# Causal attention gated by a routed mixture-of-experts layer, with residual

A Trainium2 kernel in raw Bass, and a series of changes to it. Each change is traced through the code, then its result is given.

The kernel routes tokens to experts, scatters them into `sorted_rows`, and walks 16 head pairs in three loops of `BEFORE`, `WITH` and `AFTER` steps; the middle loop also runs the expert tiles. In each step the tensor engine forms scores, transposes and output products, the scalar engine takes exponentials and copies some score chunks, the vector engine takes maxima and divides, and the sync engine loads heads and stores results. A last loop projects the attention rows, multiplies them by the expert output in `gated` and adds `x` on gpsimd. All order between engines comes from explicit semaphores. Many of these are raised by one full round at the start, so that waits written with `count(it, per, k)` also hold in the first iteration.

## The inputs

The reference program's inputs, by name, type and shape:

~~~text
L0_attn_x: bfloat16 [2, 2048, 256]
L0_attn_W_qkv: bfloat16 [256, 768]
L0_attn_b_qkv: bfloat16 [768]
L0_attn_W_out: bfloat16 [256, 256]
L0_attn_b_out: bfloat16 [256]
L0_ffn_gate_w: float32 [32, 256]
L0_ffn_Wg: float32 [32, 256, 96]
L0_ffn_Wu: float32 [32, 256, 96]
L0_ffn_Wd: float32 [32, 96, 256]
L0_ffn_cWg: float32 [16, 256, 128]
L0_ffn_cWu: float32 [16, 256, 128]
L0_ffn_cWd: float32 [16, 128, 256]
~~~

## The kernel

This version passes the check below. Parts that the changes do not touch are left out, as marked.

~~~python
import concourse.bass as bass
from concourse import mybir
from contextlib import ExitStack
def gated_attention_moe_kernel(
    nc: bass.Bass,
    x: bass.AP,
    w_qkv: bass.AP,
    bias_qk: bass.AP,
    bias_v: bass.AP,
    w_out: bass.AP,
    bias_out: bass.AP,
    gate_wt: bass.AP,
    wg: bass.AP,
    wu: bass.AP,
    wd: bass.AP,
    cwg: bass.AP,
    cwu: bass.AP,
    cwd: bass.AP,
    out: bass.AP,
):
    fp32 = mybir.dt.float32
    bf16 = mybir.dt.bfloat16
    u32 = mybir.dt.uint32
    i32 = mybir.dt.int32
    ALU = mybir.AluOpType
    ACT = mybir.ActivationFunctionType
    AX = mybir.AxisListType
    ds = bass.ds
    P = 128
    TOK, D = x.shape
    NT = TOK // P
    B = 2
    NQ = NT // B
    S = TOK // B
    H, HD = 16, 16
    HG = P // HD
    NG = H // HG
    E, _, IL = wg.shape
    C, _, IS = cwg.shape
    PER_CHUNK = E // C
    K = 4
    KC = D // P
    IT = IL + IS
    SMALL = 0.05
    EPS_BF16 = 1.00135803e-05
    TILES = TOK * K // P + E
    ROWS = (TILES + 2) * P
    PAY = D + 4
    NEG = -1.0e30
    CK = 1024
    V1 = HD + 1
    PAIRS = B * H // 2
    FF = NQ
    BEFORE = 3
    WITH = TILES // FF
    AFTER = PAIRS - BEFORE - WITH
    assert WITH * FF == TILES and FF % 2 == 0 and AFTER > 0
    ACT_UNITS = (5, 7)
    ORDER = list(range(1, NQ, 2)) + list(range(NQ - 2, -1, -2))
    UNITS = [(hh, i) for hh in range(2) for i in ORDER]
    NU = len(UNITS)
    OG = NQ // 2
    def chunks(i):
        n = P * (i + 1)
        return [(a, min(CK, n - a)) for a in range(0, n, CK)]
# ... lines 66 to 68 left out
    CPS = first_chunk[-1]
    by_act = [n == 1 or i in ACT_UNITS for _, i in UNITS for n in range(len(chunks(i)))]
    BY_ACT = sum(by_act)
    def count(it, per, k):
        return it * per + (per + k)
    sorted_rows = nc.dram_tensor("sorted_rows", [ROWS, PAY], bf16, kind="Internal").ap()
    expert_rows = nc.dram_tensor("expert_rows", [TILES * P, D], fp32, kind="Internal").ap()
    qk_dram = nc.dram_tensor("qk_dram", [B * NG, P, 2 * S], bf16, kind="Internal").ap()
    att_dram = nc.dram_tensor("att_dram", [PAIRS, P, NQ * 2 * HD], bf16, kind="Internal").ap()
    ctx = ExitStack()
    with ctx:
        def sb(name, shape, dt):
            return ctx.enter_context(nc.sbuf_tensor(name, shape, dt))
        def pb(name, shape, dt):
            return ctx.enter_context(nc.psum_tensor(name, shape, dt))
        def sem(name):
            return ctx.enter_context(nc.semaphore(name))
# ... lines 86 to 101 left out
        EE = NT * E
# ... lines 103 to 105 left out
        LATE = -(-o_x // D)
# ... lines 107 to 117 left out
        def routed(*shape):
            n = 1
            for m in shape:
                n *= m
            o_small.append(o_small[-1] + n)
            assert o_small[-1] <= (E + C) * D
            return down[:, o_small[-2]:o_small[-1]]
# ... lines 125 to 136 left out
        YC = CK
# ... lines 138 to 157 left out
        gate_split = sb("gate_split", [P, 3, KC * E], bf16)
        iota_i = sb("iota_i", [P, E], i32)
        iota_f = sb("iota_f", [P, E], fp32)
        tile_i = sb("tile_i", [P, 2], i32)
        tile_f = sb("tile_f", [P, 2], fp32)
        mean_b = sb("mean_b", [P, NT], bf16)
# ... lines 164 to 175 left out
        both_b = sb("both_b", [P, K, NT], bf16)
        same = sb("same", [P, NT], fp32)
        tmp_s = sb("tmp_s", [P, NT], fp32)
        cnt_i = sb("cnt_i", [P, E], i32)
        cum = [sb(f"cum{n}", [P, E], fp32) for n in range(2)]
        tiles_of = sb("tiles_of", [P, E], fp32)
        first_row = sb("first_row", [P, E], fp32)
        owner_cmp = sb("owner_cmp", [P, 2, E], fp32)
        owner_f = sb("owner_f", [P, 2], fp32)
        owner_i = sb("owner_i", [P, 2], i32)
        owner_row = sb("owner_row", [1, 2 * P], i32)
        slot = sb("slot", [P, K, NT], u32)
        slot_now = sb("slot_now", [P, NT], u32)
        rows_in = sb("rows_in", [P, 2, PAY], bf16)
        rows_t = sb("rows_t", [P, KC, P], fp32)
        tanh_g = sb("tanh_g", [P, IT], fp32)
        silu_g = sb("silu_g", [P, IT], fp32)
        hidden = sb("hidden", [P, 2, P], fp32)
        hidden_t = sb("hidden_t", [P, 2, P], fp32)
        rows_out = sb("rows_out", [P, 2, D], fp32)
# ... lines 196 to 215 left out
        chosen_ready, ranks_done = sem("chosen_ready"), sem("ranks_done")
        slots_ready, owners_ready, owners_loaded = sem("slots_ready"), sem("owners_ready"), sem("owners_loaded")
        scattered, router_over = sem("scattered"), sem("router_over")
        proj_done, proj_read = sem("proj_done"), sem("proj_read")
# ... lines 220 to 242 left out
        XG = 4
        CONSTS = 6
        TG = CK // P
        NX = NT * KC // TG
        QB = 512
        NP_V = NT // 2
        MADE = 15
        @block.sync
        def _(sp):
# ... lines 252 to 269 left out
                    for half, src in enumerate(pair):
                        sp.dma_start(dst[:, kc, :].rearrange("p (e h i) -> p e h i", e=n, h=2)[:, :, half, :],
                                     src[:, kc * P:(kc + 1) * P, :].rearrange("e p i -> p e i")).then_inc(up_loaded, 16)
            for n in range(B * NG * 2):
                sp.wait_ge(qk_staged, n + 1)
                sp.dma_start(qk_dram[n // 2, :, (n % 2) * S:(n % 2 + 1) * S], stage[n % 2])\
                  .then_inc(qk_stored[n % 2], 16)
            sp.wait_ge(owners_ready, 1)
            for n in range(2):
                sp.dma_start(owner_row[0:1, n * P:(n + 1) * P], owner_i[:, n:n + 1]).then_inc(owners_loaded, 16)
            for n in range(2):
                sp.wait_ge(qk_stored[n], 16 * B * NG)
            sp.dma_start(down_large[0:IL, LATE * D:E * D].rearrange("p (e d) -> p e d", e=E - LATE),
                         wd[LATE:E, :, :].rearrange("e i d -> i e d")).then_inc(down_loaded, 16)
            sp.dma_start(down_small.rearrange("p (e d) -> p e d", e=C),
                         cwd.rearrange("e i d -> i e d")).then_inc(down_loaded, 16)
            heads = qk_dram.rearrange("x (h r) n -> (x h) r n", r=HD)
            def load_head(it, hh):
                for rows, at_ in ((q_head, 0), (k_head, S)):
                    sp.dma_start(rows[hh][0:HD, :],
                                 heads[ds(it * 2 + hh, 1), :, at_:at_ + S].rearrange("a p n -> (a p) n"))\
                      .then_inc(head_loaded[hh], 16)
            def next_head(it, hh):
                sp.wait_ge(scores_done, count(it, CPS, first_chunk[NQ * (hh + 1)]))
                load_head(it + 1, hh)
            def store_outputs(it):
                sp.wait_ge(o_read, count(it, 4, 4))
                sp.dma_start(att_dram[ds(it, 1), :, :].rearrange("a p n -> (a p) n"),
                             att_sb[:, :, :, :, :].rearrange("p a b c d -> p (a b c d)")).then_inc(att_stored, 16)
            sp.sem_inc(att_stored, 16)
            for hh in range(2):
                load_head(0, hh)
            with sp.Fori(0, BEFORE) as it:
                for hh in range(2):
                    next_head(it, hh)
                store_outputs(it)
            sp.wait_ge(router_over, 1)
            sp.dma_start(down_large[0:IL, 0:LATE * D].rearrange("p (e d) -> p e d", e=LATE),
                         wd[0:LATE, :, :].rearrange("e i d -> i e d")).then_inc(down_loaded, 16)
            for par in range(2):
                sp.sem_inc(rows_stored[par], 16)
                sp.dma_start(rows_in[:, par, :], sorted_rows[par * P:(par + 1) * P, :]).then_inc(rows_loaded[par], 16)
            with sp.Fori(BEFORE, BEFORE + WITH) as it:
                for j in range(FF):
                    t = (it - BEFORE) * FF + j
                    sp.wait_ge(hidden_done, t * 2 + 2)
                    sp.dma_start(rows_in[:, j % 2, :], sorted_rows[ds((t + 2) * P, P), :])\
                      .then_inc(rows_loaded[j % 2], 16)
                    sp.wait_ge(rows_copied_out, t + 1)
                    sp.dma_start(expert_rows[ds(t * P, P), :], rows_out[:, j % 2, :])\
                      .then_inc(rows_stored[j % 2], 16)
                    if j == FF // 2:
                        next_head(it, 0)
                next_head(it, 1)
                store_outputs(it)
            for par in range(2):
                sp.wait_ge(rows_loaded[par], 16 * (TILES // 2 + 1))
                sp.wait_ge(rows_stored[par], 16 * (TILES // 2 + 1))
            sp.sem_inc(over, 1)
            half = PAIRS // B
            def load_outputs(b):
                sp.dma_start(att_all[:, b * half:(b + 1) * half, :],
                             att_dram[b * half:(b + 1) * half, :, :].rearrange("m p n -> p m n"))\
                  .then_inc(att_loaded[b], 16)
            sp.wait_ge(att_stored, 16 * (BEFORE + WITH + 1))
            load_outputs(0)
            with sp.Fori(BEFORE + WITH, PAIRS - 1) as it:
                for hh in range(2):
                    next_head(it, hh)
                store_outputs(it)
            store_outputs(PAIRS - 1)
            sp.wait_ge(att_stored, 16 * (PAIRS + 1))
            load_outputs(1)
            for par in range(2):
                sp.sem_inc(out_stored[par], 16)
            with sp.Fori(0, NT // 4) as w:
                for par in range(2):
                    sp.wait_ge(res_done, w * 2 + par + 1)
                    sp.sem_inc(sp_mark, 1)
                    sp.dma_start(x_in[par].rearrange("p (t d) -> p t d", t=2),
                                 x[ds((w * 2 + par) * 2 * P, 2 * P), :].rearrange("(t p) d -> p t d", p=P))\
                      .then_inc(x_again[par], 16)
                for par in range(2):
                    sp.wait_ge(res_done, w * 2 + par + 3)
                    sp.sem_inc(sp_mark, 1)
                    sp.dma_start(out[ds((w * 2 + par) * 2 * P, 2 * P), :].rearrange("(t p) d -> p t d", p=P),
                                 gated[par].rearrange("p (t d) -> p t d", t=2)).then_inc(out_stored[par], 16)
            for par in range(2):
                sp.wait_ge(out_stored[par], 16 * (NT // 4 + 1))
        @block.gpsimd
        def _(pool):
# ... lines 361 to 391 left out
            with pool.Fori(0, K) as k:
                pool.tensor_copy(slot_now[:, :], slot[:, ds(k, 1), :].rearrange("p a t -> p (a t)")).then_inc(pool_step, 1)
                pool.tensor_copy(pay_f[:, :, D // 2:D // 2 + 2],
                                 pay_w[:, ds(k, 1), :, :].rearrange("p a t w -> p (a t) w")).then_inc(pool_step, 1)
                pool.wait_ge(pool_step, k * 2 + 2)
                pool.sem_inc(pool_mark, 1)
                for t in range(NT):
                    pool.indirect_dma_start(sorted_rows, bass.IndirectOffsetOnAxis(ap=slot_now[:, t:t + 1], axis=0),
                                            pay[:, t, :], None).then_inc(scattered, 16)
                pool.wait_ge(scattered, (k + 1) * (16 * NT))
            pool.sem_inc(router_over, 1)
            pool.wait_ge(over, 1)
            for t in range(NT):
                pool.indirect_dma_start(y_all[:, t, :], None, expert_rows,
                                        bass.IndirectOffsetOnAxis(ap=slot[:, 0, t:t + 1], axis=0)).then_inc(gathered, 16)
            with pool.Fori(1, K) as k:
                pool.wait_ge(gathered, k * (16 * NT))
                pool.sem_inc(pool_mark, 1)
                pool.tensor_copy(slot_now[:, :], slot[:, ds(k, 1), :].rearrange("p a t -> p (a t)")).then_inc(pool_step, 1)
                pool.wait_ge(pool_step, k + 2 * K)
                pool.sem_inc(pool_mark, 1)
                for t in range(NT):
                    pool.indirect_dma_start(y_all[:, t, :], None, expert_rows,
                                            bass.IndirectOffsetOnAxis(ap=slot_now[:, t:t + 1], axis=0),
                                            compute_op=ALU.add).then_inc(gathered, 16)
            pool.sem_inc(res_done, 2)
            with pool.Fori(0, NT // 4) as w:
                for par in range(2):
                    pool.wait_ge(x_again[par], (w + 1) * 16)
                    pool.wait_ge(gated_done, w * 2 + par + 3)
                    pool.sem_inc(pool_mark, 1)
                    pool.tensor_tensor(gated[par], gated[par], x_in[par], ALU.add).then_inc(res_done, 1)
        @block.scalar
        def _(act):
            act.wait_ge(var_ready, 1)
            act.activation(std_b[:, :], var_b[:, :], ACT.Sqrt).then_inc(std_ready, 1)
            for n in range(NX):
                act.wait_ge(xt_turned, n + 1)
                act.activation(xnt[:, :, n * 4 * P:(n + 1) * 4 * P],
# ... lines 431 to 442 left out
            for n in range(B * NG * 2):
# ... lines 444 to 446 left out
                    m = NP_V + n * (S // QB) + c
                    act.wait_ge(proj_done, m + 1)
                    act.activation(stage[n % 2][:, c * QB:(c + 1) * QB], proj_bank[m % 2][:, :], ACT.Copy)\
                       .then_inc(proj_read, 1)
                act.wait_ge(proj_read, (n + 1) * (S // QB))
                g, w = (n // 2) % NG, n % 2
                act.activation(stage[n % 2], stage[n % 2], ACT.Identity,
                               bias=bqk_f[:, 2 * g + w:2 * g + w + 1]).then_inc(qk_staged, 1)
            act.sem_inc(exps_done, CPS)
            act.sem_inc(scores_copied, BY_ACT)
            def turned_out(t, ring):
                act.wait_ge(hidden_turned, t + 1)
                act.activation(hidden_t[:, :, :], ps_h.rearrange("p (c t) -> p c t", c=2), ACT.Copy)\
                   .then_inc(hidden_copied, 1)
                tokens_out(t + 1)
            def tokens_out(t):
                act.wait_ge(rows_turned, t + 1)
                act.activation(rows_t[:, :, :], ps_ft.rearrange("p (c t) -> p c t", c=KC), ACT.Copy)\
                   .then_inc(rows_copied, 1)
            def tanh_of_gate(t):
                act.wait_ge(up_done, t + 1)
                act.activation(tanh_g[:, :], ps_f[:, 0:IT], ACT.Tanh, scale=0.5).then_inc(tanh_done, 1)
            def result_out(it, j, t):
                act.wait_ge(down_done, t + 1)
                act.wait_ge(rows_stored[j % 2], ((it - BEFORE) * (FF // 2) + j // 2 + 1) * 16)
                act.activation(rows_out[:, j % 2, :], ps_h, ACT.Copy).then_inc(rows_copied_out, 1)
            def attention_step(it, with_rows):
                for u, (hh, i) in enumerate(UNITS):
                    act.wait_ge(pv_done, count(it, NU, u - 1))
                    for n, (a, w) in enumerate(chunks(i)):
                        c = first_chunk[u] + n
                        act.wait_ge(turned, count(it, CPS, c + 1))
                        act.activation(probs_t[u % 2][:, a:a + w], ps_t[c % 2][:, 0:w], ACT.Exp, scale=HD ** -0.5)\
                           .then_inc(exps_done, 1)
                    for n, (a, w) in enumerate(chunks(UNITS[u + 2][1]) if u + 2 < NU else []):
                        c = first_chunk[u + 2] + n
                        if by_act[c]:
                            act.wait_ge(scores_done, count(it, CPS, c + 1))
                            act.activation(score[(u + 2) % 3][:, a:a + w], ps_s[c % 2][:, 0:w], ACT.Copy)\
                               .then_inc(scores_copied, 1)
                    if with_rows:
                        t = (it - BEFORE) * FF + u // 2
                        if u % 2 == 0:
                            tanh_of_gate(t + 1)
                            result_out(it, u // 2, t)
                        else:
                            turned_out(t + 1, u)
# ... lines 494 to 502 left out
            act.wait_ge(o_read, 4 * PAIRS + 4)
            act.wait_ge(pv_done, NU * PAIRS + NU)
            act.wait_ge(att_loaded[0], 16)
            act.activation(att_rows[:, 0:NQ, :].rearrange("p i (m c) -> p m i c", m=PAIRS // B),
# ... lines 507 to 522 left out
        def _(dve):
            steps = [0]
            def step(ins):
                steps[0] += 1
                ins.then_inc(dve_step, 1)
                dve.wait_ge(dve_step, steps[0])
            def group(*ins):
                for i in ins:
                    steps[0] += 1
                    i.then_inc(dve_step, 1)
                dve.wait_ge(dve_step, steps[0])
# ... lines 534 to 544 left out
            step(dve.tensor_copy(mean_f[:, :], mean_b[:, :]))
            dve.tensor_scalar(var_b[:, :], var_b[:, :], EPS_BF16, None, ALU.add).then_inc(var_ready, 1)
            dve.wait_ge(consts_loaded, 16 * CONSTS)
            for n in range(3):
# ... lines 549 to 612 left out
            step(dve.tensor_scalar(pay_w[:, :, :, 0], pair_w[:, :, :], 0.5, None, ALU.mult))
            step(dve.tensor_scalar(pay_w[:, :, :, 1], both_b[:, :, :], 0.5 * SMALL, None, ALU.mult))
            dve.wait_ge(ranks_done, 1)
            ranks = ps_s[0][:, :].rearrange("p (t e) -> p t e", t=NT)
# ... lines 617 to 620 left out
            while gap < NT:
# ... lines 622 to 624 left out
                gap *= 2
            step(dve.tensor_scalar(cnt_i[:, :], src[:, NT - 1, :], float(P - 1), None, ALU.add))
            step(dve.tensor_scalar(cnt_i[:, :], cnt_i[:, :], P.bit_length() - 1, None, ALU.logical_shift_right))
            step(dve.tensor_copy(tiles_of[:, :], cnt_i[:, :]))
            step(dve.tensor_copy(cum[0][:, :], tiles_of[:, :]))
# ... lines 630 to 636 left out
            step(dve.tensor_tensor(first_row[:, :], a[:, :], tiles_of[:, :], ALU.subtract))
            step(dve.tensor_scalar(first_row[:, :], first_row[:, :], float(P), None, ALU.mult))
            step(dve.tensor_tensor(dst, src, totals, ALU.subtract))
            step(dve.tensor_tensor(dst, dst, ranks, ALU.add))
            step(dve.tensor_tensor(dst, dst, first_row[:, :].unsqueeze(1).to_broadcast([P, NT, E]), ALU.add))
            for k in range(K):
                step(dve.tensor_tensor(r_a, hot[k], dst, ALU.mult))
                step(dve.tensor_reduce(slot_f[:, k, :], r_a, AX.X, ALU.add))
            dve.tensor_copy(slot[:, :, :], slot_f[:, :, :]).then_inc(slots_ready, 1)
            step(dve.tensor_tensor(owner_cmp[:, :, :], a[:, :].unsqueeze(1).to_broadcast([P, 2, E]),
                                   tile_f[:, :].unsqueeze(2).to_broadcast([P, 2, E]), ALU.is_le))
            step(dve.tensor_reduce(owner_f[:, :], owner_cmp[:, :, :], AX.X, ALU.add))
            dve.tensor_scalar(owner_i[:, :], owner_f[:, :], float(E - 1), None, ALU.min).then_inc(owners_ready, 1)
            dve.sem_inc(rounded, CPS)
            dve.sem_inc(max_taken, NU)
            dve.sem_inc(o_read, 4)
            dve.wait_ge(proj_done, NP_V + B * NG * 2 * (S // QB))
            dve.wait_ge(v_biased, 2 * NP_V)
            def round_chunk(it, u, n):
                a, w = chunks(UNITS[u][1])[n]
                c = first_chunk[u] + n
                if n:
                    dve.wait_ge(rounded, count(it, CPS, c))
                rows = score[u % 3][:, a:a + w]
                if by_act[c]:
                    dve.wait_ge(scores_copied, count(it, BY_ACT, sum(by_act[:c + 1])))
                    src = rows
                else:
                    dve.wait_ge(scores_done, count(it, CPS, c + 1))
                    src = ps_s[c % 2][:, 0:w]
                if n == 0:
                    v = u - 3 if u >= 3 else [NU - 2, NU - 1, NU - 3][u]
                    dve.wait_ge(turned, count(it, CPS, first_chunk[v + 1] - (0 if u >= 3 else CPS)))
                dve.tensor_scalar(rows, src, 1.0, None if n == 0 else top[:, u % 4, 0:1], ALU.mult, ALU.max,
                                  accum_out=top[:, u % 4, n:n + 1]).then_inc(rounded, 1)
            def subtract_max(it, u):
                w = P * (UNITS[u][1] + 1)
                n = len(chunks(UNITS[u][1]))
                dve.wait_ge(rounded, count(it, CPS, first_chunk[u + 1]))
                dve.tensor_scalar(score[u % 3][:, 0:w], score[u % 3][:, 0:w], top[:, u % 4, n - 1:n], None,
                                  ALU.subtract).then_inc(max_taken, 1)
            def divide(it, g):
                dve.wait_ge(pv_done, count(it, NU, (g + 1) * OG))
                if g == 0:
                    dve.wait_ge(att_stored, it * 16 + 16)
                hh, par = g // 2, UNITS[g * OG][1] % 2
                o = ps_o[:, 0:OG * V1].rearrange("p (i v) -> p i v", i=OG)
                dve.reciprocal(inv_sum[:, g % 2, :], o[:, :, HD]).then_inc(inv_done, 1)
                dve.wait_ge(inv_done, it * 4 + g + 1)
                dve.tensor_tensor(att_sb[:, :, par, hh, :], o[:, :, 0:HD],
                                  inv_sum[:, g % 2, :].unsqueeze(2).to_broadcast([P, OG, HD]), ALU.mult)\
                   .then_inc(o_read, 1)
            def hidden_columns(t, ring):
                dve.wait_ge(tanh_done, t + 1)
                dve.scalar_tensor_tensor(silu_g[:, :], tanh_g[:, :], 1.0, ps_f[:, 0:IT], ALU.add, ALU.mult)\
                   .then_inc(silu_done, 1)
                dve.wait_ge(silu_done, t + 1)
                w = rows_in[:, ring, D:PAY].bitcast(fp32)
                dve.scalar_tensor_tensor(hidden[:, 0, 0:IL], silu_g[:, 0:IL], w[:, 0:1], ps_f[:, IT:IT + IL],
                                         ALU.mult, ALU.mult).then_inc(hidden_done, 1)
                dve.scalar_tensor_tensor(hidden[:, 1, 0:IS], silu_g[:, IL:IT], w[:, 1:2], ps_f[:, IT + IL:2 * IT],
                                         ALU.mult, ALU.mult).then_inc(hidden_done, 1)
            def attention_step(it, with_rows):
                round_chunk(it, 0, 0)
                subtract_max(it, 0)
                for u in range(NU):
                    if u + 1 < NU:
                        for n in range(len(chunks(UNITS[u + 1][1]))):
                            round_chunk(it, u + 1, n)
                        subtract_max(it, u + 1)
                    if with_rows and u % 2 == 1:
                        j = u // 2 + 1
                        hidden_columns((it - BEFORE) * FF + j, j % 2)
                    if u and u % OG == 0:
                        divide(it, u // OG - 1)
                divide(it, 3)
            with dve.Fori(0, BEFORE) as it:
                attention_step(it, False)
            hidden_columns(0, 0)
            with dve.Fori(BEFORE, BEFORE + WITH) as it:
                attention_step(it, True)
            with dve.Fori(BEFORE + WITH, PAIRS) as it:
                attention_step(it, False)
            dve.wait_ge(att_loaded[1], 16)
            dve.wait_ge(pv_done, NU * PAIRS + NU)
            dve.tensor_copy(att_rows[:, NQ:NT, :].rearrange("p i (m c) -> p m i c", m=PAIRS // B),
                            att_all[:, PAIRS // B:PAIRS, :].rearrange("p m (i c) -> p m i c", i=NQ))\
               .then_inc(att_sorted[1], 1)
            for n in range(NT * D // YC):
                dve.wait_ge(y_tanh_done, n + 1)
                y = y_flat[:, n * YC:(n + 1) * YC]
                dve.scalar_tensor_tensor(y, y_tanh[n % 2], 1.0, y, ALU.add, ALU.mult).then_inc(y_silu_done, 1)
            dve.wait_ge(y_silu_done, NT * D // YC)
            dve.sem_inc(s_biased_done, 2)
            dve.sem_inc(gated_done, 2)
            with dve.Fori(0, NT // 4) as w:
                for par in range(2):
                    dve.wait_ge(s_rounded, w * 2 + par + 1)
                    dve.wait_ge(gated_done, w * 2 + par + 1)
                    dve.tensor_tensor(s_biased[par].rearrange("p (t d) -> p t d", t=2),
                                      s_round[par].rearrange("p (t d) -> p t d", t=2),
                                      bo_sb[:, :].unsqueeze(1).to_broadcast([P, 2, D]), ALU.add).then_inc(s_biased_done, 1)
                for par in range(2):
                    dve.wait_ge(s_biased_done, w * 2 + par + 3)
                    dve.wait_ge(out_stored[par], w * 16 + 16)
                    dve.scalar_tensor_tensor(gated[par], y_flat[:, ds((w * 2 + par) * 2 * D, 2 * D)], 0.5, s_biased[par],
                                             ALU.mult, ALU.mult).then_inc(gated_done, 1)
        @block.tensor
        def _(pe):
# ... lines 746 to 801 left out
            def scores(it, u, n):
                hh, i = UNITS[u]
                a, w = chunks(i)[n]
                c = first_chunk[u] + n
                if i == ORDER[0] and n == 0:
                    pe.wait_ge(head_loaded[hh], it * 32 + 32)
                if by_act[(c - 2) % CPS]:
                    pe.wait_ge(scores_copied, count(it, BY_ACT, sum(by_act[:c - 1]) if c >= 2 else
                                                    sum(by_act[:CPS + c - 1]) - BY_ACT))
                else:
                    pe.wait_ge(rounded, count(it, CPS, c - 1))
                for s in range(0, w, 512):
                    e = min(512, w - s)
                    last = a + s + e == P * (i + 1)
                    mm = pe.matmul(ps_s[c % 2][:, s:s + e], q_head[hh][:, i * P:(i + 1) * P],
                                   k_head[hh][:, a + s:a + s + e], start=True, stop=True)
                    if last:
                        mm = pe.matmul(ps_s[c % 2][:, s + e - P:s + e], ident[:, :], mask[:, :],
                                       start=False, stop=True, skip_group_check=True)
                mm.then_inc(scores_done, 1)
            def turn(it, u):
                for n, (a, w) in enumerate(chunks(UNITS[u][1])):
                    c = first_chunk[u] + n
                    if n == 0:
                        pe.wait_ge(max_taken, count(it, NU, u + 1))
                    pe.wait_ge(exps_done, count(it, CPS, c - 1))
                    for s in range(0, w, P):
                        mm = pe.transpose(ps_t[c % 2][:, s:s + P], score[u % 3][:, a + s:a + s + P], ident[:, :])
                    mm.then_inc(turned, 1)
            def outputs(it, u):
                hh, i = UNITS[u]
                if u % OG == 0:
                    pe.wait_ge(o_read, count(it, 4, u // OG))
                pe.wait_ge(exps_done, count(it, CPS, first_chunk[u + 1]))
                o = (i // 2) * V1
                for k in range(i + 1):
                    mm = pe.matmul(ps_o[:, o:o + V1], probs_t[u % 2][:, k * P:(k + 1) * P],
                                   values[:, ds(it * (NQ * 2 * V1) + (k * 2 + hh) * V1, V1)],
                                   start=(k == 0), stop=(k == i))
                mm.then_inc(pv_done, 1)
            def load_owner(t):
                e = pe.value_load(owner_row[0:1, ds(t, 1)], min_val=0, max_val=E - 1)
                return e, e // PER_CHUNK
            def turn_tokens(t, ring, loads):
                pe.wait_ge(rows_loaded[ring], loads * 16)
                for kc in range(KC):
                    mm = pe.transpose(ps_ft[:, kc * P:(kc + 1) * P], rows_in[:, ring, kc * P:(kc + 1) * P], ident[:, :])
                mm.then_inc(rows_turned, 1)
            def up(t, owner):
                e, c = owner
                pe.wait_ge(rows_copied, t + 1)
                gu = ps_f[:, 0:2 * IT].rearrange("p (h i) -> p h i", h=2)
                for w, at_, n, off in ((up_large, e, IL, 0), (up_small, c, IS, IL)):
                    for kc in range(KC):
                        mm = pe.matmul(gu[:, :, off:off + n], rows_t[:, kc, :],
                                       w[:, kc, ds(at_ * (2 * n), 2 * n)].rearrange("p (h i) -> p h i", h=2),
                                       start=(kc == 0), stop=(kc == KC - 1))
                mm.then_inc(up_done, 1)
            def turn_hidden(t):
                pe.wait_ge(hidden_done, t * 2 + 2)
                for n in range(2):
                    mm = pe.transpose(ps_h[:, n * P:(n + 1) * P], hidden[:, n, :], identf[:, :])
                mm.then_inc(hidden_turned, 1)
            def down_product(t, owner):
                e, c = owner
                pe.wait_ge(hidden_copied, t + 1)
                pe.matmul(ps_h, hidden_t[0:IL, 0, :], down_large[0:IL, ds(e * D, D)], start=True, stop=False)
                pe.matmul(ps_h, hidden_t[:, 1, :], down_small[:, ds(c * D, D)],
                          start=False, stop=True).then_inc(down_done, 1)
            def attention_step(it, with_rows):
                scores(it, 0, 0)
                scores(it, 1, 0)
                owners = [load_owner((it - BEFORE) * FF + n) for n in range(2)] if with_rows else []
                for u in range(NU):
                    turn(it, u)
                    more = len(chunks(UNITS[u + 2][1])) if u + 2 < NU else 0
                    if more:
                        scores(it, u + 2, 0)
                    t = (it - BEFORE) * FF + u // 2
                    if u:
                        if with_rows:
                            if u % 2 == 1:
                                pe.wait_ge(rows_copied_out, t + 1)
                            else:
                                pe.wait_ge(hidden_copied, t + 1)
                        outputs(it, u - 1)
                    if more > 1:
                        scores(it, u + 2, 1)
                    if with_rows and u % 2 == 0:
                        up(t + 1, owners[1])
                        if u % OG == 0:
                            pe.wait_ge(o_read, count(it, 4, u // OG))
                        down_product(t, owners[0])
                        if u + 2 < NU:
                            owners = [owners[1], load_owner(t + 2)]
                    elif with_rows:
                        turn_hidden(t + 1)
                        turn_tokens(t + 2, (u // 2) % 2, (it - BEFORE) * (FF // 2) + u // 4 + 2)
                if with_rows:
                    pe.wait_ge(hidden_copied, (it - BEFORE) * FF + FF + 1)
                outputs(it, NU - 1)
            with pe.Fori(0, BEFORE) as it:
                attention_step(it, False)
            pe.wait_ge(up_loaded, 16 * 4 * KC)
            pe.wait_ge(down_loaded, 48)
            pe.wait_ge(owners_loaded, 32)
            turn_tokens(0, 0, 1)
            up(0, load_owner(0))
            pe.wait_ge(o_read, count(BEFORE, 4, 0))
            turn_hidden(0)
            turn_tokens(1, 1, 1)
            with pe.Fori(BEFORE, BEFORE + WITH) as it:
                attention_step(it, True)
            with pe.Fori(BEFORE + WITH, PAIRS) as it:
                attention_step(it, False)
            pe.wait_ge(o_read, 4 * PAIRS + 4)
            for b in range(B):
                pe.wait_ge(att_sorted[b], 1)
            with pe.Fori(0, NT // 4) as w:
                for par in range(2):
                    for i in range(2 * KC):
                        mm = pe.transpose(ps_t[par][:, i * P:(i + 1) * P],
                                          att_flat[:, ds((w * 2 + par) * 2 * D + i * P, P)], ident[:, :])
                    mm.then_inc(att_turned, 1)
                for par in range(2):
# ... lines 927 to 934 left out
def kernel(L0_attn_x, L0_attn_W_qkv, L0_attn_b_qkv, L0_attn_W_out, L0_attn_b_out, L0_ffn_gate_w,
# ... lines 936 to 956 left out
    for name, a in ins.items():
        a = np.ascontiguousarray(a)
        arrays[f"in_{name}"] = a
        args[name] = nc.dram_tensor(f"in_{name}", a.shape, mb.dt.from_np(a.dtype), kind="ExternalInput").ap()
    out = nc.dram_tensor("out_rows", (x.shape[0] * x.shape[1], d), mb.dt.float32, kind="ExternalOutput").ap()
# ... lines 962 to 965 left out
~~~

## The check

Each version is built for the chip and then run in the instruction-level simulator with its race detector on. The run must end, and the outputs must be finite and agree with the reference within bounds. A version can fail by a data race (a PSUM bank conflict among them), a semaphore race, a deadlock, NaN or inf, wrong values, a read of memory that it has not written, or a refusal by the build. The simulator fills memory that was never written with NaN and refuses most reads of bytes that still belong to an earlier tile.

## Change 1, to the kernel above

~~~diff
--- before.py
+++ after.py
@@ -182,8 +182,8 @@
         first_row = sb("first_row", [P, E], fp32)
         owner_cmp = sb("owner_cmp", [P, 2, E], fp32)
         owner_f = sb("owner_f", [P, 2], fp32)
-        owner_i = sb("owner_i", [P, 2], i32)
-        owner_row = sb("owner_row", [1, 2 * P], i32)
+        owner_i = sb("owner_i", [P, 2, 2], i32)
+        owner_row = sb("owner_row", [1, 2, 2 * P], i32)
         slot = sb("slot", [P, K, NT], u32)
         slot_now = sb("slot_now", [P, NT], u32)
         rows_in = sb("rows_in", [P, 2, PAY], bf16)
@@ -276,7 +276,8 @@
                   .then_inc(qk_stored[n % 2], 16)
             sp.wait_ge(owners_ready, 1)
             for n in range(2):
-                sp.dma_start(owner_row[0:1, n * P:(n + 1) * P], owner_i[:, n:n + 1]).then_inc(owners_loaded, 16)
+                for w in range(2):
+                    sp.dma_start(owner_row[0:1, w, n * P:(n + 1) * P], owner_i[:, n, w:w + 1]).then_inc(owners_loaded, 16)
             for n in range(2):
                 sp.wait_ge(qk_stored[n], 16 * B * NG)
             sp.dma_start(down_large[0:IL, LATE * D:E * D].rearrange("p (e d) -> p e d", e=E - LATE),
@@ -646,7 +647,9 @@
             step(dve.tensor_tensor(owner_cmp[:, :, :], a[:, :].unsqueeze(1).to_broadcast([P, 2, E]),
                                    tile_f[:, :].unsqueeze(2).to_broadcast([P, 2, E]), ALU.is_le))
             step(dve.tensor_reduce(owner_f[:, :], owner_cmp[:, :, :], AX.X, ALU.add))
-            dve.tensor_scalar(owner_i[:, :], owner_f[:, :], float(E - 1), None, ALU.min).then_inc(owners_ready, 1)
+            step(dve.tensor_scalar(owner_i[:, :, 0], owner_f[:, :], float(E - 1), None, ALU.min))
+            dve.tensor_scalar(owner_i[:, :, 1], owner_i[:, :, 0], PER_CHUNK.bit_length() - 1, None,
+                              ALU.logical_shift_right).then_inc(owners_ready, 1)
             dve.sem_inc(rounded, CPS)
             dve.sem_inc(max_taken, NU)
             dve.sem_inc(o_read, 4)
@@ -840,8 +843,8 @@
                                    start=(k == 0), stop=(k == i))
                 mm.then_inc(pv_done, 1)
             def load_owner(t):
-                e = pe.value_load(owner_row[0:1, ds(t, 1)], min_val=0, max_val=E - 1)
-                return e, e // PER_CHUNK
+                return [pe.value_load(owner_row[0:1, w, ds(t, 1)], min_val=0, max_val=m - 1)
+                        for w, m in ((0, E), (1, C))]
             def turn_tokens(t, ring, loads):
                 pe.wait_ge(rows_loaded[ring], loads * 16)
                 for kc in range(KC):
@@ -871,7 +874,6 @@
             def attention_step(it, with_rows):
                 scores(it, 0, 0)
                 scores(it, 1, 0)
-                owners = [load_owner((it - BEFORE) * FF + n) for n in range(2)] if with_rows else []
                 for u in range(NU):
                     turn(it, u)
                     more = len(chunks(UNITS[u + 2][1])) if u + 2 < NU else 0
@@ -888,18 +890,19 @@
                     if more > 1:
                         scores(it, u + 2, 1)
                     if with_rows and u % 2 == 0:
-                        up(t + 1, owners[1])
+                        nonlocal_owner[0] = nonlocal_owner[0] if u else load_owner(t)
+                        owner, nonlocal_owner[0] = nonlocal_owner[0], load_owner(t + 1)
+                        up(t + 1, nonlocal_owner[0])
                         if u % OG == 0:
                             pe.wait_ge(o_read, count(it, 4, u // OG))
-                        down_product(t, owners[0])
-                        if u + 2 < NU:
-                            owners = [owners[1], load_owner(t + 2)]
+                        down_product(t, owner)
                     elif with_rows:
                         turn_hidden(t + 1)
                         turn_tokens(t + 2, (u // 2) % 2, (it - BEFORE) * (FF // 2) + u // 4 + 2)
                 if with_rows:
                     pe.wait_ge(hidden_copied, (it - BEFORE) * FF + FF + 1)
                 outputs(it, NU - 1)
+            nonlocal_owner = [None]
             with pe.Fori(0, BEFORE) as it:
                 attention_step(it, False)
             pe.wait_ge(up_loaded, 16 * 4 * KC)
~~~

The chunk index is computed on the vector engine beside the expert index, both travel through a widened `owner_row` in four transfers, and the tensor engine carries the current pair in `nonlocal_owner`. Two things are to be checked: whether all of `owner_row` has landed before the first `value_load` reads it, and whether `up` and `down_product` each receive the expert and chunk of their own tile.

Each of the four transfers adds 16, so `pe.wait_ge(owners_loaded, 32)` counts half of 64. The sync engine issues all four before `load_head(0, hh)`. A head load has 16 partitions and 16 source rows, so it uses all 16 DMA engines, and each engine's increment lands only after every earlier write from that engine (the Trainium skill, "DMA: Bandwidth & Descriptors"). In iteration 0 `scores` waits for `head_loaded[0]` at 32, the full count of both loads. The first `load_owner` comes three iterations later, when `owner_row` has landed.

`step` finishes `owner_i[:, :, 0]` before the shift reads it, and the shift raises `owners_ready`. A shift by `PER_CHUNK.bit_length() - 1` divides by a power-of-two `PER_CHUNK`. At u = 0 the pairs of t and t + 1 are loaded: `owner` goes to `down_product(t, owner)`, `nonlocal_owner[0]` to `up(t + 1, ...)`. At the next even u, t has grown by one and the held pair belongs to it. Each loop pass reloads at u = 0, so both calls get their own tile's pair.

Verdict: it passes the check.

Result: the version passed the check.

## Change 2, on top of change 1

~~~diff
--- before.py
+++ after.py
@@ -419,7 +419,7 @@
             with pool.Fori(0, NT // 4) as w:
                 for par in range(2):
                     pool.wait_ge(x_again[par], (w + 1) * 16)
-                    pool.wait_ge(gated_done, w * 2 + par + 3)
+                    pool.wait_ge(gated_done, w * 2 + par + 1)
                     pool.sem_inc(pool_mark, 1)
                     pool.tensor_tensor(gated[par], gated[par], x_in[par], ALU.add).then_inc(res_done, 1)
         @block.scalar
@@ -907,7 +907,7 @@
                 attention_step(it, False)
             pe.wait_ge(up_loaded, 16 * 4 * KC)
             pe.wait_ge(down_loaded, 48)
-            pe.wait_ge(owners_loaded, 32)
+            pe.wait_ge(owners_loaded, 64)
             turn_tokens(0, 0, 1)
             up(0, load_owner(0))
             pe.wait_ge(o_read, count(BEFORE, 4, 0))
~~~

The gpsimd wait on `gated_done` in the final loop is lowered by two, and the tensor engine's wait on `owners_loaded` is raised from 32 to 64. Two things are to be checked: whether the gpsimd wait implies that the vector engine has written `gated[par]` for the same step, and whether 64 is the count reached exactly when all transfers into `owner_row` have landed.

The vector engine opens with `dve.sem_inc(gated_done, 2)`, so its product for step (w, par) raises `gated_done` to w * 2 + par + 3. The gpsimd wait is w * 2 + par + 1. At w = 0, par = 0 that is 1, which the opening 2 already meets, so beyond that opening the add on `gated[0]` needs only `x_again[0]` at 16. The add raises `res_done` from 2 to 3. This releases the sync engine's store of `gated[0]`, which takes `out_stored[0]` from 16 to 32.

The product of the same step waits for `s_biased_done` at 3 and `out_stored[0]` at 16. The 16 comes from `sp.sem_inc(out_stored[par], 16)` before any store. The vector engine may therefore write `gated[0]` while the store of step 0 reads it, and the add itself may take in what `gated[0]` held before the product.

The transfers into `owner_row` number four, two values of `n` by two of `w`, at 16 each. The count 64 means that all have landed, so this place holds. The data race is on `gated[0]`.

Verdict: it fails with a data race.

Result: the version failed with a data race.

~~~text
RaceCondition: Single-core race (core 0)
WRITE(work) without proper synchronization with prior op READ(work) that updates out_stored0 to 32, but this WRITE only waited on out_stored0 >= 16. The prior op is SDMA packets on HWDGE queue of SP (qSPDynamicHW) engines 0,1,2,3,4,5,6,7,8,9,10,11,12,13,14,15 (#435 on engine 0).
Prior Instruction I-644 :  SP DMACopy out=[dt.float32@out_rows_set:R[SP_tmp_642][[256, 128], [32768, 2], [1, 256]], R64[SP_bcreg1_lo:SP_bcreg1_hi]] in=[dt.float32@work_set+8192:[[9216, 128], [256, 2], [1, 256]], R64[SP_bcreg1_lo:SP_bcreg1_hi]] queue=qSPDynamicHW mode=Copy oob_is_err=True cce_op=AluOpType.bypass single_packet=False ant_dge_precooked=True  update:S[out_stored0]+=16
[cut]
~~~

## Change 3, on top of change 1

~~~diff
--- before.py
+++ after.py
@@ -419,7 +419,7 @@
             with pool.Fori(0, NT // 4) as w:
                 for par in range(2):
                     pool.wait_ge(x_again[par], (w + 1) * 16)
-                    pool.wait_ge(gated_done, w * 2 + par + 3)
+                    pool.wait_ge(gated_done, w * 2 + par + 1)
                     pool.sem_inc(pool_mark, 1)
                     pool.tensor_tensor(gated[par], gated[par], x_in[par], ALU.add).then_inc(res_done, 1)
         @block.scalar
@@ -731,11 +731,9 @@
                 dve.scalar_tensor_tensor(y, y_tanh[n % 2], 1.0, y, ALU.add, ALU.mult).then_inc(y_silu_done, 1)
             dve.wait_ge(y_silu_done, NT * D // YC)
             dve.sem_inc(s_biased_done, 2)
-            dve.sem_inc(gated_done, 2)
             with dve.Fori(0, NT // 4) as w:
                 for par in range(2):
                     dve.wait_ge(s_rounded, w * 2 + par + 1)
-                    dve.wait_ge(gated_done, w * 2 + par + 1)
                     dve.tensor_tensor(s_biased[par].rearrange("p (t d) -> p t d", t=2),
                                       s_round[par].rearrange("p (t d) -> p t d", t=2),
                                       bo_sb[:, :].unsqueeze(1).to_broadcast([P, 2, D]), ALU.add).then_inc(s_biased_done, 1)
@@ -907,7 +905,7 @@
                 attention_step(it, False)
             pe.wait_ge(up_loaded, 16 * 4 * KC)
             pe.wait_ge(down_loaded, 48)
-            pe.wait_ge(owners_loaded, 32)
+            pe.wait_ge(owners_loaded, 64)
             turn_tokens(0, 0, 1)
             up(0, load_owner(0))
             pe.wait_ge(o_read, count(BEFORE, 4, 0))
~~~

The vector engine's opening increment of `gated_done` and its wait on that semaphore before writing `s_biased` are removed, the gpsimd wait is lowered by two, and the `owners_loaded` wait becomes 64. Two things are to be checked: whether `s_biased[par]` is rewritten only after its previous reader has finished, and whether the gpsimd wait on `gated_done` implies that `gated[par]` holds the current step's product.

`s_biased[par]` is written by `dve.tensor_tensor` in the first inner loop and read by `dve.scalar_tensor_tensor` in the second, which adds to `gated_done`. At w = 0 the products of par 0 and par 1 run, and at w = 1 `s_biased[0]` is written again. The waits passed by then are `s_rounded` at 3, `s_biased_done` at 3 and 4, and `out_stored[par]` at 16. They speak for `s_round`, for the writes of `s_biased` and for the output buffers. The read by the product of par 0 is reported by `gated_done`, whose wait is removed, so the write races with that read.

On a chip one vector operation in between removed the stale read that was measured between a write and a dependent read (the Trainium skill, "VectorE: DVE Perf Modes"). Here the write follows the read, a case that page does not measure, and the product of par 1 stands between them, so a chip may not show the fault; the race detector asks for a wait all the same.

`gated_done` now starts at 0, and the product of (w, par) brings it to w * 2 + par + 1, exactly the gpsimd wait. That place holds. The race on `s_biased[0]` decides.

Verdict: it fails with a data race.

Result: the version failed with a data race.

~~~text
RaceCondition: Single-core race (core 0)
WRITE(work) without proper synchronization with prior op READ(work) which is DVE instruction #2214, but this WRITE is only synchronized with DVE instructions through #2213.
Prior Instruction I-4410 : DVE TensorScalarPtr out=[dt.float32@work_set+8192:[[9216, 128], [1, 512]]] in=[dt.float32@down_set:R[DVE_tmp_4417][[12288, 128], [1, 512]], 0.5, dt.bfloat16@work_set+14336:[[18432, 128], [1, 512]]] op0=AluOpType.mult reverse0=False op1=AluOpType.mult reverse1=False apply_transpose=False is_tensor_scalar_addr=False is_scalar_tensor_tensor=True is_tensor_tensor_scan=False negate_second_output=False  update:S[gated_done]++1
[cut]
~~~
